# A change to a kernel

A Trainium2 kernel in raw Bass. Each change is traced through the code before it is run; then its result is given, and at the end why.

## The inputs

From the reference program:

~~~python
kernel_name = 'mk_adj_ffn_d1_adj_r2_de0453'
_drawn_inputs = setup_inputs
def setup_inputs(seed: int=0):
    np.random.seed(seed)
    _w = jnp.asarray
    def _rec_inputs():
        import jax
        import jax.numpy as jnp
        _gk = jax.random.key(seed)
        x = -0.000929 + 1 * jax.random.normal(jax.random.fold_in(_gk, 1), (128, 64, 256), jnp.float32)
        _a = jax.random.bernoulli(jax.random.fold_in(_gk, 2), 0.0625, (64, 64))
        adj = _a.astype(jnp.int32)
        return (x, adj)
    x, adj = _rec_inputs()
    def _L0_gnn_setup():
        import jax, jax.numpy as jnp
        import numpy as np
        B, K, DIN, DOUT = (32, 64, 256, 256)
        key = jax.random.key(seed)
        k1, k2, k3, k4 = jax.random.split(key, 4)
        x = jax.random.normal(k1, (B, K, DIN), dtype=jnp.float32)
        adj = jax.random.randint(k2, (K, K), 0, 2, dtype=jnp.int32)
        W = jax.random.normal(k3, (DOUT, 2 * DIN), dtype=jnp.float32) * 0.02
        b = jax.random.normal(k4, (DOUT,), dtype=jnp.float32) * 0.02
        return {'x': x, 'adj': adj, 'W': W, 'b': b}
    _L0_gnn_all = _L0_gnn_setup()
    _L0_gnn_in = {k: v for k, v in _L0_gnn_all.items() if k in ('W', 'b')}
    del _L0_gnn_all
    def _L0_ffn_setup():
        import jax, jax.numpy as jnp
        import numpy as np
        NUM_EXPERTS = 8
        TOP_K = 2
        key = jax.random.key(seed)
        ks = jax.random.split(key, 5)
        B, N, E, H, X = (8, 1024, 256, 384, NUM_EXPERTS)
        s_in = 0.02
        return {'x': jax.random.normal(ks[0], (B, N, E), dtype=jnp.float32), 'Wg': jax.random.normal(ks[1], (E, X), dtype=jnp.float32) * s_in, 'bg': jnp.zeros((X,), dtype=jnp.float32), 'W1': jax.random.normal(ks[2], (X, E, H), dtype=jnp.float32) * (1.0 / np.sqrt(E)), 'b1': jnp.zeros((X, H), dtype=jnp.float32), 'W2': jax.random.normal(ks[3], (X, H, E), dtype=jnp.float32) * (1.0 / np.sqrt(H)), 'b2': jnp.zeros((X, E), dtype=jnp.float32)}
    _L0_ffn_all = _L0_ffn_setup()
    _L0_ffn_in = {k: v for k, v in _L0_ffn_all.items() if k in ('Wg', 'bg', 'W1', 'b1', 'W2', 'b2')}
    del _L0_ffn_all
    return {'x': x, 'adj': adj, 'L0_gnn_W': _L0_gnn_in['W'], 'L0_gnn_b': _L0_gnn_in['b'], 'L0_ffn_Wg': _L0_ffn_in['Wg'], 'L0_ffn_bg': _L0_ffn_in['bg'], 'L0_ffn_W1': _L0_ffn_in['W1'], 'L0_ffn_b1': _L0_ffn_in['b1'], 'L0_ffn_W2': _L0_ffn_in['W2'], 'L0_ffn_b2': _L0_ffn_in['b2']}
def setup_inputs(seed=0):
    import zlib
    import numpy as np
    out = dict(_drawn_inputs(seed))
    spreads = {'L0_ffn_bg': (0.0, 0.1), 'L0_ffn_b1': (0.0, 0.324), 'L0_ffn_b2': (0.0, 0.1)}
    factors = {}
    for name, (base, spread) in spreads.items():
        noise = np.random.default_rng([zlib.crc32(name.encode()), seed]).standard_normal(out[name].shape)
        drawn = base * np.exp(spread * noise) if base else spread * noise
        out[name] = jnp.asarray(drawn.astype(out[name].dtype))
    for name, factor in factors.items():
        out[name] = (out[name] * factor).astype(out[name].dtype)
    return out
~~~

## The kernel

This version passes the check below. Parts that the changes do not touch are left out, as marked.

~~~python
def build(nc, x, adj, adj_t, gnn_wt, gnn_b, wg, bg, w1, b1_t, w2, b2, consts_f, consts_h, out):
    from contextlib import ExitStack
    import concourse.bass as bass
    from concourse import mybir
    F32, F16, BF16 = mybir.dt.float32, mybir.dt.float16, mybir.dt.bfloat16
    I32, U32 = mybir.dt.int32, mybir.dt.uint32
    ALU = mybir.AluOpType
    ACT = mybir.ActivationFunctionType
    AX_X = mybir.AxisListType.X
    ds = bass.ds
    P = 128
    B, NODES, D = x.shape
    TOKENS = B * NODES
    TILES = TOKENS // P
    EXPERTS, _, H = w1.shape
    GROUP = 4
    GROUPS = TILES // GROUP
    DC, HC = D // P, H // P
    EPS = 1e-5
    X_SCALE = 256.0
    W_SCALE = 1024.0
    H_SCALE = 64.0
    OUT_SCALE = H_SCALE * W_SCALE
    BLOCK = 256
    HALVES = BLOCK // P
    LIST_ROWS = TOKENS + BLOCK
    BLOCKS = 2 * TOKENS // BLOCK + EXPERTS
    ZERO_LIST = EXPERTS * LIST_ROWS
    ROWS = ZERO_LIST + BLOCK
    TAIL = 16
    ROW32 = D + TAIL
    ROW16 = 2 * ROW32
    RING = 4 * GROUP
    WCOLS = DC * H
    BRING = 4
    WRING = 4
    WSPARE = 8
    AHEAD = 7
    col = 0
    cols = {}
    for name, n in (("ident", P), ("iota", 2 * GROUP * EXPERTS), ("list_start", GROUP * EXPERTS),
                    ("token", TILES), ("mask", 3), ("mask3", 1), ("block_row", BLOCKS), ("block", BLOCKS),
                    ("whole", EXPERTS * (TOKENS // BLOCK)), ("zero", EXPERTS), ("spare", HALVES), ("landed", BLOCKS),
                    ("euler", GROUP), ("eps", 1)):
        cols[name] = (col, n)
        col += n
    NCF = col
    lists = nc.dram_tensor("lists", [ROWS, ROW32], I32).ap()
    lists16 = lists.bitcast(F16)
    with ExitStack() as ctx:
        def sb(name, shape, dt):
            return ctx.enter_context(nc.sbuf_tensor(name, shape, dt))
        leads = []
        def sem(name, lead=0):
            semaphore = ctx.enter_context(nc.semaphore(name))
            if lead:
                leads.append((semaphore, lead))
            return semaphore
        def lead_of(semaphore):
            return sum(lead for other, lead in leads if other is semaphore)
        bank = [ctx.enter_context(nc.psum_tensor(f"bank{i}", [P, 512], F32)) for i in range(8)]
# ... lines 62 to 67 left out
        X = sb("X", [P, TILES * D], F32)
        cf = sb("cf", [P, NCF], F32)
        ch = sb("ch", [P, 2 * P], F16)
        def const(name):
            a, n = cols[name]
            return cf[:, a:a + n]
# ... lines 74 to 104 left out
        row = sb("row", [P, RING * ROW32], I32)
        row16 = row[:, :].bitcast(F16)
        row_f = row[:, :].bitcast(F32)
# ... lines 108 to 112 left out
        chose2 = sb("chose2", [P, GROUP * 2 * EXPERTS], F32)
        chose = sb("chose", [P, GROUP * EXPERTS], F16)
        chose_g = sb("chose_g", [P, EXPERTS], F32)
        before = sb("before", [P, EXPERTS], F16)
# ... lines 117 to 121 left out
        ge = sb("ge", [P, GROUP], F32)
        gd = sb("gd", [P, GROUP], F32)
        gates = sb("gates", [P, GROUP * 2], F32)
        gate2 = sb("gate2", [P, GROUP * 2 * EXPERTS], F32)
# ... lines 126 to 137 left out
        skip = sb("skip", [P, EXPERTS], F32)
        passed = sb("passed", [P, BLOCKS * EXPERTS], F32)
        skipped = sb("skipped", [P, BLOCKS * EXPERTS], F32)
        owner_f = sb("owner_f", [P, BLOCKS], F32)
        start_f = sb("start_f", [P, 2 * BLOCKS], F32)
        owner = sb("owner", [P, BLOCKS], I32)
        weights_at = sb("weights_at", [P, BLOCKS], I32)
        start = sb("start", [P, BLOCKS], I32)
        list_end = sb("list_end", [P, EXPERTS], I32)
        zeros = sb("zeros", [P, HALVES * ROW32], I32)
        changes = sb("changes", [P, 3 * BLOCKS], F32)
        landed = sb("landed", [P, BLOCKS], I32)
        XCOLS = 2 * DC * BLOCK
        xT = X[:, 0:BRING * XCOLS // 2].bitcast(F16)
        tail = sb("tail", [P, BRING * HALVES * TAIL], I32)
        tail_f = tail[:, :].bitcast(F32)
        HCOLS = 2 * HC * BLOCK
        hf = w_in[:, 0:HCOLS]
        hh = w_in[:, HCOLS:HCOLS + HCOLS // 2].bitcast(F16)
        hl = w_in[:, HCOLS + HCOLS // 2:2 * HCOLS].bitcast(F16)
# ... lines 158 to 165 left out
        s_g0 = sem("s_g0")
        s_gate = sem("s_gate")
        s_tails = sem("s_tails", lead=4)
# ... lines 169 to 203 left out
        s_chose = sem("s_chose", lead=3)
# ... lines 205 to 217 left out
        s_tab = sem("s_tab")
        s_tables = sem("s_tables")
        s_pad = sem("s_pad")
# ... lines 221 to 236 left out
        N_CONST = 6
        def in_loop(s):
            return not isinstance(s, int)
        def has(s, g):
            return in_loop(s) or 0 <= g < GROUPS
        def has_tile(s, t):
            return in_loop(s) or 0 <= t < TILES
        def wait(eng, semaphore, value):
            if not isinstance(value, int) or value > 0:
                eng.wait_ge(semaphore, value + lead_of(semaphore))
        def give_leads(eng, *semaphores):
            for semaphore in semaphores:
                eng.sem_inc(semaphore, lead_of(semaphore))
        def apart(eng, s):
            if in_loop(s):
                eng.sem_inc(s_apart, 1)
        def ring(g):
            return (g % (RING // GROUP)) * GROUP
        block = ctx.enter_context(nc.Block())
        @block.sync
        def _(sp):
            sp.dma_start(X3[:, 0:GROUP, :], x_dram[:, 0:GROUP, :]).then_inc(s_x, 16)
            w1_dram = w1.rearrange("x (c p) h -> p x c h", p=P)
            w2_dram = w2.rearrange("x (c p) h -> p x c h", p=P)
            def w_load(k):
                e, which = k % EXPERTS, k // EXPERTS
                src = (w1_dram, w2_dram)[which][:, e]
                wait(sp, s_wl, k - len(matrix_at) + 1)
                sp.dma_start(matrix_at[k % len(matrix_at)].rearrange("p (c h) -> p c h", h=src.shape[2]),
                             src).then_inc(s_w[k % len(matrix_at)], 16)
            def x_load(g):
                sp.wait_ge(s_x, 16 * g)
                sp.dma_start(X3[:, g * GROUP:(g + 1) * GROUP, :],
                             x_dram[:, g * GROUP:(g + 1) * GROUP, :]).then_inc(s_x, 16)
# ... lines 271 to 275 left out
            def transposes(g):
                wait(sp, s_x1, GROUP * (g + 1))
                sp.dma_start(out_dram[:, ds(g * GROUP, GROUP), :],
                             X3[:, ds(g * GROUP, GROUP), :]).then_inc(s_out, 16)
                for j in range(GROUP):
                    t = g * GROUP + j
                    sp.wait_ge(s_lo2, t + 1)
                    apart(sp, g)
                    wait(sp, s_sp, t - GROUP + 1)
                    apart(sp, g)
                    sp.dma_start_transpose(
                        gT[:, j * 2 * D:(j + 1) * 2 * D].rearrange("p (c t) -> p c t", t=P),
                        row16[:, ds((ring(g) + j) * ROW16, 2 * D)]).then_inc(s_gT[j], 16)
            def load_and_transpose(g):
                sp.wait_ge(s_x, (g + AHEAD) * 16)
                sp.dma_start(X3[:, ds((g + AHEAD) * GROUP, GROUP), :],
                             x_dram[:, ds((g + AHEAD) * GROUP, GROUP), :]).then_inc(s_x, 16)
                transposes(g)
# ... lines 294 to 296 left out
            with sp.Fori(2, GROUPS - AHEAD) as g:
                load_and_transpose(g)
            with sp.Fori(GROUPS - AHEAD, GROUPS) as g:
                transposes(g)
            sp.wait_ge(s_zeros, 2)
            sp.wait_ge(s_tables, 1)
            for e in range(EXPERTS):
                r = sp.value_load(list_end[0:1, e:e + 1], min_val=0, max_val=ROWS - BLOCK)
                sp.dma_start(lists[ds(r, BLOCK), :].rearrange("(p h) c -> p (h c)", h=HALVES),
                             zeros[:, :]).then_inc(s_pad, 16)
            sp.dma_start(lists[ZERO_LIST:ROWS, :].rearrange("(p h) c -> p (h c)", h=HALVES),
                         zeros[:, :]).then_inc(s_pad, 16)
            sp.wait_ge(s_pad, 16 * (EXPERTS + 1))
            sp.wait_ge(s_listed, 1)
            sp.wait_ge(s_tables, 2)
            sp.wait_ge(s_out, 16 * GROUPS)
            def load_rows(n, i):
                b = BRING * n + i
                r = sp.value_load(start[0:1, ds(b, 1)], min_val=0, max_val=ROWS - BLOCK)
                wait(sp, s_hp, HC * (b - BRING + 1))
                sp.dma_start_transpose(
                    xT[:, i * XCOLS:(i + 1) * XCOLS].rearrange("p (c t) -> p c t", t=BLOCK),
                    lists16[ds(r, BLOCK), 0:2 * D]).then_inc(s_xT[i], 16)
            def load_tail(n, i):
                b = BRING * n + i
                r = sp.value_load(start[0:1, ds(b, 1)], min_val=0, max_val=ROWS - BLOCK)
                if in_loop(n):
                    sp.wait_ge(s_part[i % 2], 16 * HALVES * (2 * n - 1 + i // 2))
                sp.dma_start(tail[:, i * HALVES * TAIL:(i + 1) * HALVES * TAIL]
                             .rearrange("p (h c) -> p h c", c=TAIL),
                             lists[ds(r, BLOCK), D:ROW32].rearrange("(h p) c -> p h c", p=P)
                             ).then_inc(s_tail[i], 16)
# ... lines 329 to 341 left out
            for i in range(BRING):
                if i < 2:
                    load_rows(last, i + 2)
                sp.wait_ge(s_part[i % 2], 16 * HALVES * (2 * last - 1 + i // 2))
                load_tail(last, i)
        @block.gpsimd
        def _(pool):
            nc.gpsimd.memset(adjt_i[:, :], 0).then_inc(s_adjz, 1)
            give_leads(pool, s_tails, s_ge)
            pool.wait_ge(s_adjz, 1)
# ... lines 352 to 356 left out
            pool.dma_start(b2s[:, :], b2.rearrange("x e -> (x e)").partition_broadcast(P)).then_inc(s_b12, 16)
            nc.gpsimd.memset(zeros[:, :], 0).then_inc(s_zeros, 1)
            row3 = row[:, :].rearrange("p (t c) -> p t c", c=ROW32)
            nc.gpsimd.memset(row3[:, :, D + 1 + EXPERTS:ROW32], 0)
            pool.wait_ge(s_const, 16 * N_CONST)
            pool.wait_ge(s_zeros, 1)
            nc.gpsimd.tensor_copy(zeros[:, :].rearrange("p (h c) -> p h c", c=ROW32)[:, :, D],
                                  const("spare")).then_inc(s_zeros, 1)
            m = const("mask")
            nc.gpsimd.tensor_copy(bpart[:, 0:D], bb[:, :]).then_inc(s_bias, 1)
            pool.wait_ge(s_bias, 1)
            nc.gpsimd.tensor_tensor(brest[:, 0:D], bb[:, :], bpart[:, 0:D], ALU.subtract).then_inc(s_bias, 1)
            pool.wait_ge(s_bias, 2)
            nc.gpsimd.tensor_copy(bpart[:, D:2 * D], brest[:, 0:D]).then_inc(s_bias, 1)
            pool.wait_ge(s_bias, 3)
            nc.gpsimd.tensor_tensor(brest[:, D:2 * D], brest[:, 0:D], bpart[:, D:2 * D],
                                    ALU.subtract).then_inc(s_bias, 1)
            pool.wait_ge(s_bias, 4)
            nc.gpsimd.tensor_copy(bpart[:, 2 * D:3 * D], brest[:, D:2 * D]).then_inc(s_bias, 1)
            pool.wait_ge(s_bias, 5)
            nc.gpsimd.tensor_scalar(bmask[:, 0:D], bpart[:, 0:D], m[:, 0:1], 1.0, ALU.mult, ALU.mult)
            nc.gpsimd.tensor_scalar(bmask[:, D:2 * D], bpart[:, D:2 * D], m[:, 1:2], 1.0,
                                    ALU.mult, ALU.mult).then_inc(s_bias, 1)
            pool.wait_ge(s_bias, 6)
            nc.gpsimd.tensor_tensor(bmask[:, 0:D], bmask[:, 0:D], bmask[:, D:2 * D], ALU.add).then_inc(s_bias, 1)
            pool.wait_ge(s_bias, 7)
            nc.gpsimd.tensor_scalar(bmask[:, D:2 * D], bpart[:, 2 * D:3 * D], m[:, 2:3], 1.0,
                                    ALU.mult, ALU.mult).then_inc(s_bias, 1)
            pool.wait_ge(s_bias, 8)
            nc.gpsimd.tensor_tensor(bias_rows[:, :], bmask[:, 0:D], bmask[:, D:2 * D], ALU.add).then_inc(s_bias, 1)
            for k in range(2 * EXPERTS):
                e, which = k % EXPERTS, k // EXPERTS
# ... lines 389 to 391 left out
                pool.wait_ge(s_w[k % len(matrix_at)], 16 * (k // len(matrix_at) + 1))
                wait(pool, s_wl, k)
                nc.gpsimd.tensor_scalar(w_sc[:, :], matrix, W_SCALE, 1.0,
                                        ALU.mult, ALU.mult).then_inc(s_wsc, 1)
                pool.wait_ge(s_wsc, k + 1)
                pool.wait_ge(s_wh, k + 1)
                nc.gpsimd.tensor_tensor(lo, w_sc[:, :], hi, ALU.subtract).then_inc(s_wl, 1)
            def exponentials(g):
                wait(pool, s_g0, g)
                pool.wait_ge(s_gap, g + 1)
                nc.gpsimd.tensor_tensor(ge[:, :], const("euler"), gap[:, ds(g * GROUP, GROUP)],
                                        ALU.pow).then_inc(s_ge, 1)
            def tails(g, k):
                n = EXPERTS
                first = k * GROUP * ROW32
                span = slice(first, first + GROUP * ROW32)
                nc.gpsimd.tensor_copy(row[:, span].rearrange("p (t c) -> p t c", c=ROW32)[:, :, D],
                                      cf[:, ds(g * GROUP + cols["token"][0], GROUP)])
                pool.wait_ge(s_g0, g + 1)
                nc.gpsimd.tensor_tensor(gates[:, GROUP:2 * GROUP], gates[:, 0:GROUP], ge[:, :],
                                        ALU.mult).then_inc(s_gate, 1)
                wait(pool, s_chose, g + 1)
                pool.wait_ge(s_gate, 2 * g + 1)
                g4 = gate2[:, :].rearrange("p (t r e) -> p t r e", r=2, e=n)
                nc.gpsimd.tensor_tensor(g4, chose2[:, :].rearrange("p (t r e) -> p t r e", r=2, e=n),
                                        gates[:, :].rearrange("p (r t) -> p t r", r=2).unsqueeze(3)
                                        .to_broadcast([P, GROUP, 2, n]), ALU.mult).then_inc(s_gate, 1)
                pool.wait_ge(s_gate, 2 * g + 2)
                nc.gpsimd.tensor_tensor(
                    row_f[:, span].rearrange("p (t c) -> p t c", c=ROW32)[:, :, D + 1:D + 1 + n],
                    g4[:, :, 0, :], g4[:, :, 1, :], ALU.add).then_inc(s_tails, 1)
            def scatters(g, k, half):
                if half == 0:
                    wait(pool, s_tails, g + 1)
                    apart(pool, g)
                    pool.wait_ge(s_place, g + 1)
                    apart(pool, g)
                for j in range(half * GROUP // 2, (half + 1) * GROUP // 2):
                    slot = k * GROUP + j
                    for r in range(2):
                        pool.indirect_dma_start(
                            out=lists,
                            out_offset=bass.IndirectOffsetOnAxis(
                                ap=place[:, 2 * slot + r:2 * slot + r + 1], axis=0),
                            in_=row[:, slot * ROW32:(slot + 1) * ROW32], in_offset=None,
                        ).then_inc(s_scat[k], 16)
            NR = RING // GROUP
            PER = 16 * 2 * GROUP
            def scattered(n, k):
                pool.wait_ge(s_scat[k], PER * (n + 1))
                pool.sem_inc(s_free, 1)
            def turn(g, k, before_this, last=False):
                scatters(g, k, 0)
                if before_this is not None:
                    scattered(before_this, (k - 1) % NR)
                if not last:
                    exponentials(g + 1)
                scatters(g, k, 1)
                if not last:
                    tails(g + 1, (k + 1) % NR)
            exponentials(0)
            tails(0, 0)
            for k in range(NR):
                turn(k, k, 0 if k else None)
            with pool.Fori(1, GROUPS // NR - 1) as n:
                for k in range(NR):
                    turn(n * NR + k, k, n if k else n - 1)
            n = GROUPS // NR - 1
            for k in range(NR):
                turn(n * NR + k, k, n if k else n - 1, last=k == NR - 1)
            pool.wait_ge(s_scat[NR - 1], PER * (GROUPS // NR))
            pool.sem_inc(s_listed, 1)
            pool.dma_start(out[TOKENS:TOKENS + BLOCK, :].rearrange("(p h) d -> p h d", h=HALVES),
                           zeros[:, :].bitcast(F32).rearrange("p (h c) -> p h c", c=ROW32)[:, :, 0:D]
                           ).then_inc(s_spare, 16)
            pool.wait_ge(s_spare, 16)
            pool.wait_ge(s_out, 16 * GROUPS)
            pool.wait_ge(s_tables, 3)
            def add_results(n, i):
                b, k = BRING * n + i, i % 2
                if in_loop(n):
                    before = pool.value_load(landed[0:1, ds(b, 1)], min_val=1, max_val=16 * HALVES * BLOCKS)
                else:
                    before = 16 * HALVES * ((b + 1) // 2)
                pool.wait_ge(s_tail[i], 16 * (n + 1))
                wait(pool, s_part[1 - k], before)
                apart(pool, n)
                pool.wait_ge(s_y, HALVES * (b + 1))
                apart(pool, n)
                for h in range(HALVES):
                    at = (i * HALVES + h) * TAIL
                    pool.indirect_dma_start(
                        out=out,
                        out_offset=bass.IndirectOffsetOnAxis(ap=tail[:, at:at + 1], axis=0),
                        in_=y[:, (k * HALVES + h) * D:(k * HALVES + h + 1) * D], in_offset=None,
                        compute_op=ALU.add, bounds_check=TOKENS + BLOCK - 1,
                    ).then_inc(s_part[k], 16)
            for i in range(BRING):
                add_results(0, i)
            with pool.Fori(1, BLOCKS // BRING) as n:
                for i in range(BRING):
                    add_results(n, i)
            for k in range(2):
                pool.wait_ge(s_part[k], 16 * HALVES * (BLOCKS // 2))
        @block.scalar
        def _(act):
            act.dma_start(cf[:, :], consts_f).then_inc(s_const, 16)
            act.dma_start(ch[:, :], consts_h).then_inc(s_const, 16)
            act.dma_start(gw[:, :].rearrange("p (c o) -> p c o", o=D),
# ... lines 501 to 505 left out
            def step(s, j):
                tau = GROUP * s + j
                if has_tile(s, tau):
                    k = j
                    src = X[:, ds(tau * D, D)]
                    wait(act, s_nm1, s + 1)
                    wait(act, s_lo1, tau - 3)
                    wait(act, s_nbp, tau - 3)
                    nc.scalar.activation(xf1[:, k * D:(k + 1) * D], src, ACT.Identity,
                                         bias=nm1[:, ds(tau, 1)], scale=rs1[:, ds(tau, 1)])
                    nc.scalar.activation(xn1[:, k * 2 * D:k * 2 * D + D], src, ACT.Identity,
                                         bias=nm1[:, ds(tau, 1)], scale=rs1[:, ds(tau, 1)]).then_inc(s_hi1, 1)
                if has_tile(s, tau - 3):
                    k = (j + 1) % 2
                    act.wait_ge(s_nbp, tau - 2)
                    wait(act, s_gnn, tau - 4)
                    nc.scalar.activation(z[:, k * 2 * D:(k + 1) * 2 * D], ps_nb[k][:, :], ACT.Copy,
                                         scale=1.0 / X_SCALE).then_inc(s_z, 1)
                if has_tile(s, tau - 11):
# ... lines 525 to 527 left out
                    src = X[:, ds(t * D, D)]
                    wait(act, s_nm2, g + 1)
                    wait(act, s_lo2, t - 1)
                    wait(act, s_free, g - RING // GROUP + 1)
                    nc.scalar.activation(xf2[:, k * D:(k + 1) * D], src, ACT.Identity,
                                         bias=nm2[:, ds(t, 1)], scale=rs2[:, ds(t, 1)])
                    nc.scalar.activation(row16[:, ds((ring(g) + jj) * ROW16, D)], src, ACT.Identity,
                                         bias=nm2[:, ds(t, 1)], scale=rs2[:, ds(t, 1)]).then_inc(s_hi2, 1)
                for when, g, mv, sd, mv_ready, sd_ready in ((0, s + 1, mv1, sd1, s_mv1, s_sd1),
                                                            (1, s - 2, mv2, sd2, s_mv2, s_sd2)):
                    if j == when and has(s, g):
                        wait(act, mv_ready, g + 1)
                        nc.scalar.activation(sd[:, :], mv[:, 1:2 * GROUP:2], ACT.Sqrt,
                                             bias=const("eps"), scale=1.0 / X_SCALE ** 2).then_inc(sd_ready, 1)
# ... lines 542 to 553 left out
            def gelus(b, k):
                act.reg_load(experts[k], owner[0:1, ds(b, 1)])
                e = act.snap(experts[k], donate=False, min_val=0, max_val=EXPERTS - 1)
                for c in range(HC):
                    act.wait_ge(s_hp, HC * b + c + 1)
                    wait(act, s_hl, HC * (b - 2) + c + 1)
                    a = (k * HC + c) * BLOCK
                    nc.scalar.activation(hf[:, a:a + BLOCK], ps_h[k][c][:, 0:BLOCK], ACT.Gelu,
                                         bias=b1s[:, ds(e * HC + c, 1)],
                                         scale=1.0 / (X_SCALE * W_SCALE)).then_inc(s_gelu, 1)
            def weigh(n, i):
                b, k = BRING * n + i, i % 2
                e = act.snap(experts[k], donate=False, min_val=0, max_val=EXPERTS - 1)
                act.wait_ge(s_tail[i], 16 * (n + 1))
                wait(act, s_part[k], 16 * HALVES * (2 * n + i // 2))
                act.wait_ge(s_yp, b + 1)
                for h in range(HALVES):
                    nc.scalar.activation(
                        y[:, (k * HALVES + h) * D:(k * HALVES + h + 1) * D], ps_y[k][:, h * D:(h + 1) * D],
                        ACT.Identity, bias=const("zero")[:, 0:1],
                        scale=tail_f[:, ds(e + ((i * HALVES + h) * TAIL + 1), 1)]).then_inc(s_y0, 1)
# ... lines 575 to 657 left out
            def owner_weights(b, k):
                pe.reg_load(w_at[k], weights_at[0:1, ds(b, 1)])
            def base(k):
                return pe.snap(w_at[k], donate=False, min_val=0, max_val=(EXPERTS - 1) * WCOLS)
# ... lines 662 to 703 left out
        def _(dve):
# ... lines 705 to 707 left out
            def set_up():
# ... lines 709 to 716 left out
                NW = DC * EXPERTS
# ... lines 718 to 724 left out
                v.tensor_scalar(deg_rows[:, :], ps_place[:, 0:P], const("mask3"), None, ALU.mult).then_inc(s_deg, 1)
            def cut_weights(k):
                e, which = k % EXPERTS, k // EXPERTS
                dve.wait_ge(s_w[k % len(matrix_at)], 16 * (k // len(matrix_at) + 1))
                v.tensor_scalar((w1h, w2h)[which][:, e * WCOLS:(e + 1) * WCOLS], matrix_at[k % len(matrix_at)],
                                W_SCALE, None, ALU.mult).then_inc(s_wh, 1)
            def inverse(g, sd, rs, sd_ready, rs_ready, now):
                dve.wait_ge(sd_ready, now)
                v.reciprocal(rs[:, ds(g * GROUP, GROUP)], sd[:, :]).then_inc(rs_ready, 1)
            def shifts(g, mv, rs, nm, rs_ready, nm_ready, now):
                dve.wait_ge(rs_ready, now)
                v.scalar_tensor_tensor(
                    out=nm[:, ds(g * GROUP, GROUP)], in0=mv[:, 0:2 * GROUP:2], scalar=-1.0,
                    in1=rs[:, ds(g * GROUP, GROUP)], op0=ALU.mult, op1=ALU.mult).then_inc(nm_ready, 1)
            def aggregate(g, stat, mv, bn_ready, bn_now, mv_ready, nm_ready, now):
                if in_loop(now) or now > 0:
                    dve.wait_ge(nm_ready, now)
                dve.wait_ge(bn_ready, bn_now)
                apart(dve, g)
                for i in range(GROUP):
                    last = v.bn_aggr(mv[:, 2 * i:2 * i + 2], stat[:, 6 * i:6 * i + 6])
                last.then_inc(mv_ready, 1)
            def step(s, j, ahead):
# ... lines 748 to 776 left out
                if has_tile(s, tau - 5):
                    k = (j + 1) % 2
                    xt = X[:, ds((tau - 5) * D, D)]
                    dve.wait_ge(s_gnn, now)
                    v.tensor_tensor(xt, ps_gnn[k][:, 0:D], xt, ALU.add).then_inc(s_x1, 1)
                if j == 0 and has(s, s - 5):
                    best_gates(slot)
# ... lines 784 to 791 left out
                if has_tile(s, tau + 8):
# ... lines 793 to 795 left out
                    if jj == 0:
                        wait(dve, s_mv1, ahead)
                        apart(dve, s)
                    v.bn_stats(stat1[:, jj * 6:jj * 6 + 6], X[:, ds((tau + 8) * D, D)]).then_inc(s_bn1, 1)
# ... lines 800 to 817 left out
                    shifts(s - 2, mv2, rs2, nm2, s_rs2, s_nm2, slot)
                if has_tile(s, tau - 12):
                    g, k = s - 3, j % 2
                    a = (ring(g) + j) * ROW16
                    dve.wait_ge(s_hi2, now)
                    v.tensor_tensor(row16[:, ds(a + D, D)], xf2[:, k * D:(k + 1) * D],
                                    row16[:, ds(a, D)], ALU.subtract).then_inc(s_lo2, 1)
                if choosing:
                    either(s - 4, slot)
                if j == 3 and has(s, s + 2):
                    aggregate(s + 2, stat1, mv1, s_bn1, GROUP * (s + 3), s_mv1, s_nm1, ahead)
                if j == 0 and has(s, s - 2):
                    aggregate(s - 2, stat2, mv2, s_bn2, now, s_mv2, s_nm2, slot)
            n = EXPERTS
            def best_scores(g, slot):
                dve.wait_ge(s_score, slot)
                apart(dve, g)
                for i in range(GROUP):
                    last = v.max(best[:, 8 * i:8 * i + 8], score[:, n * i:n * (i + 1)])
                last.then_inc(s_best, 1)
            def best_indices(g, slot):
                dve.wait_ge(s_best, slot)
                apart(dve, g)
                for i in range(GROUP):
                    last = v.max_index(best_i[:, 8 * i:8 * i + 8], best[:, 8 * i:8 * i + 8],
                                       score[:, n * i:n * (i + 1)])
                last.then_inc(s_best_i, 1)
            def indices_as_floats(g, slot):
                b3 = best[:, :].rearrange("p (t k) -> p t k", k=8)
                v.tensor_tensor(gap[:, ds(g * GROUP, GROUP)], b3[:, :, 1], b3[:, :, 0],
                                ALU.subtract).then_inc(s_gap, 1)
                dve.wait_ge(s_best_i, slot)
                v.tensor_copy(best_f[:, :].rearrange("p (t r) -> p t r", r=2),
                              best_i[:, :].rearrange("p (t k) -> p t k", k=8)[:, :, 0:2]).then_inc(s_best_f, 1)
            def one_hot(g, slot):
                dve.wait_ge(s_best_f, slot)
                dve.wait_ge(s_tails, slot)
                v.tensor_tensor(chose2[:, :].rearrange("p (q e) -> p q e", e=n),
                                const("iota").rearrange("p (q e) -> p q e", e=n),
                                best_f[:, :].unsqueeze(2).to_broadcast([P, 2 * GROUP, n]),
                                ALU.is_equal).then_inc(s_chose2, 1)
            def either(g, slot):
                dve.wait_ge(s_chose2, slot)
                c4 = chose2[:, :].rearrange("p (t r e) -> p t r e", r=2, e=n)
                v.tensor_tensor(chose[:, :].rearrange("p (t e) -> p t e", e=n),
                                c4[:, :, 0, :], c4[:, :, 1, :], ALU.add).then_inc(s_chose, 1)
            def group_counts(g, slot):
                dve.wait_ge(s_chose, slot)
                v.tensor_reduce(chose_g[:, :], chose[:, :].rearrange("p (t e) -> p e t", e=n),
                                AX_X, ALU.add).then_inc(s_chose_g, 1)
            def gate_divisors(slot):
                dve.wait_ge(s_ge, slot)
                v.tensor_scalar(gd[:, :], ge[:, :], 1.0, OUT_SCALE, ALU.add, ALU.mult).then_inc(s_gd, 1)
            def best_gates(slot):
                dve.wait_ge(s_gd, slot)
                v.reciprocal(gates[:, 0:GROUP], gd[:, :]).then_inc(s_g0, 1)
            def expert_places(slot):
                dve.wait_ge(s_pp, slot)
                v.tensor_tensor(place_e[:, :], ps_place[:, 0:GROUP * n], const("list_start"),
                                ALU.add).then_inc(s_place_e, 1)
            def add_counts(slot):
                dve.wait_ge(s_chose_g, slot)
                v.tensor_tensor(before[:, :], before[:, :], chose_g[:, :], ALU.add)
            def chosen_places(slot):
                dve.wait_ge(s_place_e, slot)
                v.tensor_tensor(place2[:, :].rearrange("p (t r e) -> p t r e", r=2, e=n),
                                chose2[:, :].rearrange("p (t r e) -> p t r e", r=2, e=n),
                                place_e[:, :].rearrange("p (t e) -> p t e", e=n).unsqueeze(2)
                                .to_broadcast([P, GROUP, 2, n]), ALU.mult).then_inc(s_place2, 1)
            def sum_places(slot):
                dve.wait_ge(s_place2, slot)
                v.tensor_reduce(place_f[:, :], place2[:, :].rearrange("p (q e) -> p q e", e=n), AX_X,
                                ALU.add).then_inc(s_place_f, 1)
            def write_places(g, slot):
                dve.wait_ge(s_place_f, slot)
                v.tensor_copy(place[:, ds(2 * ring(g), 2 * GROUP)], place_f[:, :]).then_inc(s_place, 1)
# ... lines 894 to 909 left out
            dve.wait_ge(s_b12, 32)
            v.tensor_scalar(b2s[:, :], b2s[:, :], OUT_SCALE, None, ALU.mult).then_inc(s_b2, 1)
            dve.wait_ge(s_b2, 1)
            most = TOKENS // BLOCK
            dve.wait_ge(s_cntp, 1)
            v.tensor_copy(count[:, :], ps_place[:, 0:n]).then_inc(s_tab, 1)
            dve.wait_ge(s_tab, 1)
            v.tensor_tensor(list_end[:, :], count[:, :], const("list_start")[:, 0:n], ALU.add).then_inc(s_tables, 1)
            v.tensor_tensor(full[:, :].rearrange("p (e k) -> p e k", k=most),
                            count[:, :].unsqueeze(2).to_broadcast([P, n, most]),
                            const("whole").rearrange("p (e k) -> p e k", k=most), ALU.is_gt).then_inc(s_tab, 1)
            dve.wait_ge(s_tab, 2)
            v.tensor_reduce(nblk[:, :], full[:, :].rearrange("p (e k) -> p e k", k=most), AX_X,
                            ALU.add).then_inc(s_tab, 1)
            dve.wait_ge(s_tab, 3)
            v.tensor_tensor_scan(cum[:, :], nblk[:, :], const("zero"), 0.0, ALU.add, ALU.add).then_inc(s_tab, 1)
            v.tensor_scalar(skip[:, :], nblk[:, :], -float(BLOCK), float(LIST_ROWS), ALU.mult,
                            ALU.add).then_inc(s_tab, 1)
            dve.wait_ge(s_tab, 5)
            p3 = passed[:, :].rearrange("p (b e) -> p b e", e=n)
            v.tensor_tensor(p3, cum[:, :].unsqueeze(1).to_broadcast([P, BLOCKS, n]),
                            const("block").unsqueeze(2).to_broadcast([P, BLOCKS, n]),
                            ALU.is_le).then_inc(s_tab, 1)
            dve.wait_ge(s_tab, 6)
            v.tensor_tensor(skipped[:, :].rearrange("p (b e) -> p b e", e=n), p3,
                            skip[:, :].unsqueeze(1).to_broadcast([P, BLOCKS, n]), ALU.mult).then_inc(s_tab, 1)
            v.tensor_reduce(owner_f[:, :], p3, AX_X, ALU.add).then_inc(s_tab, 1)
            dve.wait_ge(s_tab, 7)
            v.tensor_reduce(start_f[:, 0:BLOCKS], skipped[:, :].rearrange("p (b e) -> p b e", e=n), AX_X,
                            ALU.add).then_inc(s_tab, 1)
            dve.wait_ge(s_tab, 8)
            v.tensor_scalar(owner[:, :], owner_f[:, :], float(EXPERTS - 1), None, ALU.min).then_inc(s_tab, 1)
            dve.wait_ge(s_tab, 10)
            v.tensor_scalar(weights_at[:, :], owner[:, :], float(WCOLS), None, ALU.mult).then_inc(s_tab, 1)
            v.tensor_tensor(start_f[:, BLOCKS:2 * BLOCKS], start_f[:, 0:BLOCKS], const("block_row"),
                            ALU.add).then_inc(s_tab, 1)
            dve.wait_ge(s_tab, 12)
            v.tensor_scalar(start[:, :], start_f[:, BLOCKS:2 * BLOCKS], float(ZERO_LIST), None,
                            ALU.min).then_inc(s_tables, 1)
            c0, c1, c2 = (changes[:, i * BLOCKS:(i + 1) * BLOCKS] for i in range(3))
            v.memset(c0[:, 0:1], 1.0)
            v.tensor_tensor(c0[:, 1:BLOCKS], owner_f[:, 1:BLOCKS], owner_f[:, 0:BLOCKS - 1], ALU.subtract)
            v.tensor_scalar(c1, owner_f[:, :], float(EXPERTS), None, ALU.is_ge).then_inc(s_tab, 1)
            dve.wait_ge(s_tab, 13)
            v.tensor_tensor(c2, c0, c1, ALU.max).then_inc(s_tab, 1)
            dve.wait_ge(s_tab, 14)
            v.tensor_scalar(c0, c2, 1.0, 16.0 * HALVES, ALU.min, ALU.mult).then_inc(s_tab, 1)
            dve.wait_ge(s_tab, 15)
            v.tensor_tensor(landed[:, :], c0, const("landed"), ALU.add).then_inc(s_tables, 1)
            experts = {}
            def cut(b, k):
                if not (isinstance(b, int) and b == 0):
                    experts[1 - k] = dve.value_load(owner[0:1, ds(b - 1, 1)], min_val=0, max_val=EXPERTS - 1)
                for c in range(HC):
                    a = (k * HC + c) * BLOCK
                    dve.wait_ge(s_gelu, HC * b + c + 1)
                    wait(dve, s_yp, b - 1)
                    v.tensor_scalar(hh[:, a:a + BLOCK], hf[:, a:a + BLOCK], H_SCALE, None,
                                    ALU.mult).then_inc(s_hh, 1)
                    dve.wait_ge(s_hh, HC * b + c + 1)
                    v.scalar_tensor_tensor(out=hl[:, a:a + BLOCK], in0=hf[:, a:a + BLOCK],
                                           scalar=H_SCALE, in1=hh[:, a:a + BLOCK],
                                           op0=ALU.mult, op1=ALU.subtract).then_inc(s_hl, 1)
            def results(n, i):
                b, k = BRING * n + i, i % 2
                e = experts[k]
                for h in range(HALVES):
                    yh = y[:, (k * HALVES + h) * D:(k * HALVES + h + 1) * D]
                    dve.wait_ge(s_y0, HALVES * b + h + 1)
                    v.scalar_tensor_tensor(
                        out=yh, in0=b2s[:, ds(e * D, D)], scalar=tail_f[:, ds(e + ((i * HALVES + h) * TAIL + 1), 1)],
                        in1=yh, op0=ALU.mult, op1=ALU.add).then_inc(s_y, 1)
            dve.wait_ge(s_tables, 2)
            cut(0, 0)
            for i in range(1, BRING):
# ... lines 985 to 992 left out
def host_constants(tokens, experts, group, block):
# ... lines 994 to 996 left out
    blocks = 2 * tokens // block + experts
    list_rows = tokens + block
    def rows(a):
        return np.broadcast_to(np.asarray(a, np.float32).reshape(1, -1), (p, np.size(a)))
    parts = [
        np.eye(p, dtype=np.float32),
        rows(np.tile(np.arange(experts), 2 * group)),
        rows(np.tile(np.arange(experts) * list_rows, group)),
        (np.arange(tiles)[None, :] * p + np.arange(p)[:, None]).astype(np.float32),
        (np.arange(p)[:, None] == np.arange(3)[None, :]).astype(np.float32),
        (np.arange(p)[:, None] < 3).astype(np.float32),
        rows(np.arange(blocks) * block),
        rows(np.arange(blocks)),
        rows(np.tile(np.arange(tokens // block) * block, experts)),
        rows(np.zeros(experts)),
        (tokens + np.arange(p)[:, None] * (block // p) + np.arange(block // p)[None, :]).astype(np.float32),
        rows(16 * (block // p) * ((np.arange(blocks) - 1) // 2)),
        rows(np.e * np.ones(group)),
        np.full((p, 1), 1e-5 / 256.0 ** 2, np.float32),
    ]
    below = (np.arange(p)[:, None] < np.arange(p)[None, :]).astype(np.float16)
    return (np.ascontiguousarray(np.concatenate(parts, 1)),
            np.ascontiguousarray(np.concatenate([below, np.ones((p, p), np.float16)], 1)))
def kernel(x, adj, L0_gnn_W, L0_gnn_b, L0_ffn_Wg, L0_ffn_bg, L0_ffn_W1, L0_ffn_b1, L0_ffn_W2, L0_ffn_b2):
    import concourse.bacc as bacc
    import numpy as np
# ... lines 1023 to 1026 left out
    experts, _, h = w1.shape
# ... lines 1028 to 1033 left out
        "b1_t": b1.reshape(experts, h // 128, 128).transpose(2, 0, 1).reshape(128, -1),
        "w2": np.asarray(L0_ffn_W2), "b2": np.asarray(L0_ffn_b2),
        "consts_f": consts_f, "consts_h": consts_h,
    }
    arrays = {k: np.ascontiguousarray(a) for k, a in arrays.items()}
    nc = bacc.Bacc("TRN2", target_bir_lowering=False, num_devices=1)
    args = {k: nc.dram_tensor(f"in_{k}", a.shape, mybir.dt.from_np(a.dtype), kind="ExternalInput").ap()
            for k, a in arrays.items()}
    tokens = x.shape[0] * x.shape[1]
    out = nc.dram_tensor("out_x", [tokens + 256, x.shape[2]], mybir.dt.float32, kind="ExternalOutput").ap()
    build(nc, **args, out=out)
    result = run_bass_kernel_spmd(nc, [{f"in_{k}": a for k, a in arrays.items()}], core_ids=[0])
    return result.results[0]["out_x"][:tokens].reshape(x.shape)
~~~

## The check

Each version is built for the chip and then run in the instruction-level simulator with its race detector on. The run must end, and the outputs must be finite and agree with the reference within bounds. A version can fail by a data race, a semaphore race, a deadlock, NaN or inf, wrong values, a read of memory that it has not written, or a refusal by the build. The simulator fills memory that was never written with NaN and refuses most reads of bytes that still belong to an earlier tile.

## Change 1, to the kernel above

~~~diff
--- before.py
+++ after.py
@@ -26,7 +26,7 @@
     LIST_ROWS = TOKENS + BLOCK
     BLOCKS = 2 * TOKENS // BLOCK + EXPERTS
     ZERO_LIST = EXPERTS * LIST_ROWS
-    ROWS = ZERO_LIST + BLOCK
+    ROWS = ZERO_LIST + 2 * BLOCK
     TAIL = 16
     ROW32 = D + TAIL
     ROW16 = 2 * ROW32
@@ -35,12 +35,13 @@
     BRING = 4
     WRING = 4
     WSPARE = 8
+    LATE = 13
     AHEAD = 7
     col = 0
     cols = {}
     for name, n in (("ident", P), ("iota", 2 * GROUP * EXPERTS), ("list_start", GROUP * EXPERTS),
-                    ("token", TILES), ("mask", 3), ("mask3", 1), ("block_row", BLOCKS), ("block", BLOCKS),
-                    ("whole", EXPERTS * (TOKENS // BLOCK)), ("zero", EXPERTS), ("spare", HALVES), ("landed", BLOCKS),
+                    ("token", TILES), ("mask", 3), ("mask3", 1), ("block_row", BLOCKS), ("block", BLOCKS), ("zeros_at", BLOCKS),
+                    ("whole", EXPERTS * (TOKENS // BLOCK)), ("zero", EXPERTS), ("spare", 2 * HALVES), ("landed", BLOCKS),
                     ("euler", GROUP), ("eps", 1)):
         cols[name] = (col, n)
         col += n
@@ -144,8 +145,8 @@
         weights_at = sb("weights_at", [P, BLOCKS], I32)
         start = sb("start", [P, BLOCKS], I32)
         list_end = sb("list_end", [P, EXPERTS], I32)
-        zeros = sb("zeros", [P, HALVES * ROW32], I32)
-        changes = sb("changes", [P, 3 * BLOCKS], F32)
+        zeros = sb("zeros", [P, 2 * HALVES * ROW32], I32)
+        changes = sb("changes", [P, 2 * BLOCKS], F32)
         landed = sb("landed", [P, BLOCKS], I32)
         XCOLS = 2 * DC * BLOCK
         xT = X[:, 0:BRING * XCOLS // 2].bitcast(F16)
@@ -252,6 +253,25 @@
                 eng.sem_inc(s_apart, 1)
         def ring(g):
             return (g % (RING // GROUP)) * GROUP
+        def tails(eng, ops, g, k):
+            n = EXPERTS
+            first = k * GROUP * ROW32
+            span = slice(first, first + GROUP * ROW32)
+            ops.tensor_copy(row[:, span].rearrange("p (t c) -> p t c", c=ROW32)[:, :, D],
+                                  cf[:, ds(g * GROUP + cols["token"][0], GROUP)])
+            eng.wait_ge(s_g0, g + 1)
+            ops.tensor_tensor(gates[:, GROUP:2 * GROUP], gates[:, 0:GROUP], ge[:, :],
+                                    ALU.mult).then_inc(s_gate, 1)
+            wait(eng, s_chose, g + 1)
+            eng.wait_ge(s_gate, 2 * g + 1)
+            g4 = gate2[:, :].rearrange("p (t r e) -> p t r e", r=2, e=n)
+            ops.tensor_tensor(g4, chose2[:, :].rearrange("p (t r e) -> p t r e", r=2, e=n),
+                                    gates[:, :].rearrange("p (r t) -> p t r", r=2).unsqueeze(3)
+                                    .to_broadcast([P, GROUP, 2, n]), ALU.mult).then_inc(s_gate, 1)
+            eng.wait_ge(s_gate, 2 * g + 2)
+            ops.tensor_tensor(
+                row_f[:, span].rearrange("p (t c) -> p t c", c=ROW32)[:, :, D + 1:D + 1 + n],
+                g4[:, :, 0, :], g4[:, :, 1, :], ALU.add).then_inc(s_tails, 1)
         block = ctx.enter_context(nc.Block())
         @block.sync
         def _(sp):
@@ -303,10 +323,12 @@
             for e in range(EXPERTS):
                 r = sp.value_load(list_end[0:1, e:e + 1], min_val=0, max_val=ROWS - BLOCK)
                 sp.dma_start(lists[ds(r, BLOCK), :].rearrange("(p h) c -> p (h c)", h=HALVES),
-                             zeros[:, :]).then_inc(s_pad, 16)
-            sp.dma_start(lists[ZERO_LIST:ROWS, :].rearrange("(p h) c -> p (h c)", h=HALVES),
-                         zeros[:, :]).then_inc(s_pad, 16)
-            sp.wait_ge(s_pad, 16 * (EXPERTS + 1))
+                             zeros[:, 0:HALVES * ROW32]).then_inc(s_pad, 16)
+            sp.dma_start(lists[ZERO_LIST:ZERO_LIST + BLOCK, :].rearrange("(p h) c -> p (h c)", h=HALVES),
+                         zeros[:, 0:HALVES * ROW32]).then_inc(s_pad, 16)
+            sp.dma_start(lists[ZERO_LIST + BLOCK:ROWS, :].rearrange("(p h) c -> p (h c)", h=HALVES),
+                         zeros[:, HALVES * ROW32:2 * HALVES * ROW32]).then_inc(s_pad, 16)
+            sp.wait_ge(s_pad, 16 * (EXPERTS + 2))
             sp.wait_ge(s_listed, 1)
             sp.wait_ge(s_tables, 2)
             sp.wait_ge(s_out, 16 * GROUPS)
@@ -398,28 +420,11 @@
                 nc.gpsimd.tensor_tensor(lo, w_sc[:, :], hi, ALU.subtract).then_inc(s_wl, 1)
             def exponentials(g):
                 wait(pool, s_g0, g)
+                if not in_loop(g) and g > LATE:
+                    wait(pool, s_tails, g)
                 pool.wait_ge(s_gap, g + 1)
                 nc.gpsimd.tensor_tensor(ge[:, :], const("euler"), gap[:, ds(g * GROUP, GROUP)],
                                         ALU.pow).then_inc(s_ge, 1)
-            def tails(g, k):
-                n = EXPERTS
-                first = k * GROUP * ROW32
-                span = slice(first, first + GROUP * ROW32)
-                nc.gpsimd.tensor_copy(row[:, span].rearrange("p (t c) -> p t c", c=ROW32)[:, :, D],
-                                      cf[:, ds(g * GROUP + cols["token"][0], GROUP)])
-                pool.wait_ge(s_g0, g + 1)
-                nc.gpsimd.tensor_tensor(gates[:, GROUP:2 * GROUP], gates[:, 0:GROUP], ge[:, :],
-                                        ALU.mult).then_inc(s_gate, 1)
-                wait(pool, s_chose, g + 1)
-                pool.wait_ge(s_gate, 2 * g + 1)
-                g4 = gate2[:, :].rearrange("p (t r e) -> p t r e", r=2, e=n)
-                nc.gpsimd.tensor_tensor(g4, chose2[:, :].rearrange("p (t r e) -> p t r e", r=2, e=n),
-                                        gates[:, :].rearrange("p (r t) -> p t r", r=2).unsqueeze(3)
-                                        .to_broadcast([P, GROUP, 2, n]), ALU.mult).then_inc(s_gate, 1)
-                pool.wait_ge(s_gate, 2 * g + 2)
-                nc.gpsimd.tensor_tensor(
-                    row_f[:, span].rearrange("p (t c) -> p t c", c=ROW32)[:, :, D + 1:D + 1 + n],
-                    g4[:, :, 0, :], g4[:, :, 1, :], ALU.add).then_inc(s_tails, 1)
             def scatters(g, k, half):
                 if half == 0:
                     wait(pool, s_tails, g + 1)
@@ -447,10 +452,10 @@
                 if not last:
                     exponentials(g + 1)
                 scatters(g, k, 1)
-                if not last:
-                    tails(g + 1, (k + 1) % NR)
+                if not last and (in_loop(g) or g + 1 < LATE):
+                    tails(pool, nc.gpsimd, g + 1, (k + 1) % NR)
             exponentials(0)
-            tails(0, 0)
+            tails(pool, nc.gpsimd, 0, 0)
             for k in range(NR):
                 turn(k, k, 0 if k else None)
             with pool.Fori(1, GROUPS // NR - 1) as n:
@@ -461,7 +466,7 @@
                 turn(n * NR + k, k, n if k else n - 1, last=k == NR - 1)
             pool.wait_ge(s_scat[NR - 1], PER * (GROUPS // NR))
             pool.sem_inc(s_listed, 1)
-            pool.dma_start(out[TOKENS:TOKENS + BLOCK, :].rearrange("(p h) d -> p h d", h=HALVES),
+            pool.dma_start(out[TOKENS:TOKENS + 2 * BLOCK, :].rearrange("(p h) d -> p h d", h=2 * HALVES),
                            zeros[:, :].bitcast(F32).rearrange("p (h c) -> p h c", c=ROW32)[:, :, 0:D]
                            ).then_inc(s_spare, 16)
             pool.wait_ge(s_spare, 16)
@@ -484,7 +489,7 @@
                         out=out,
                         out_offset=bass.IndirectOffsetOnAxis(ap=tail[:, at:at + 1], axis=0),
                         in_=y[:, (k * HALVES + h) * D:(k * HALVES + h + 1) * D], in_offset=None,
-                        compute_op=ALU.add, bounds_check=TOKENS + BLOCK - 1,
+                        compute_op=ALU.add, bounds_check=TOKENS + 2 * BLOCK - 1,
                     ).then_inc(s_part[k], 16)
             for i in range(BRING):
                 add_results(0, i)
@@ -824,6 +829,8 @@
                                     row16[:, ds(a, D)], ALU.subtract).then_inc(s_lo2, 1)
                 if choosing:
                     either(s - 4, slot)
+                if j == 0 and not in_loop(s) and LATE <= s - 5 < GROUPS:
+                    tails(dve, v, s - 5, (s - 5) % (RING // GROUP))
                 if j == 3 and has(s, s + 2):
                     aggregate(s + 2, stat1, mv1, s_bn1, GROUP * (s + 3), s_mv1, s_nm1, ahead)
                 if j == 0 and has(s, s - 2):
@@ -944,18 +951,16 @@
             v.tensor_tensor(start_f[:, BLOCKS:2 * BLOCKS], start_f[:, 0:BLOCKS], const("block_row"),
                             ALU.add).then_inc(s_tab, 1)
             dve.wait_ge(s_tab, 12)
-            v.tensor_scalar(start[:, :], start_f[:, BLOCKS:2 * BLOCKS], float(ZERO_LIST), None,
+            v.tensor_tensor(start[:, :], start_f[:, BLOCKS:2 * BLOCKS], const("zeros_at"),
                             ALU.min).then_inc(s_tables, 1)
-            c0, c1, c2 = (changes[:, i * BLOCKS:(i + 1) * BLOCKS] for i in range(3))
+            c0, c1 = (changes[:, i * BLOCKS:(i + 1) * BLOCKS] for i in range(2))
             v.memset(c0[:, 0:1], 1.0)
-            v.tensor_tensor(c0[:, 1:BLOCKS], owner_f[:, 1:BLOCKS], owner_f[:, 0:BLOCKS - 1], ALU.subtract)
-            v.tensor_scalar(c1, owner_f[:, :], float(EXPERTS), None, ALU.is_ge).then_inc(s_tab, 1)
+            v.tensor_tensor(c0[:, 1:BLOCKS], owner_f[:, 1:BLOCKS], owner_f[:, 0:BLOCKS - 1],
+                            ALU.subtract).then_inc(s_tab, 1)
             dve.wait_ge(s_tab, 13)
-            v.tensor_tensor(c2, c0, c1, ALU.max).then_inc(s_tab, 1)
+            v.tensor_scalar(c1, c0, 1.0, 16.0 * HALVES, ALU.min, ALU.mult).then_inc(s_tab, 1)
             dve.wait_ge(s_tab, 14)
-            v.tensor_scalar(c0, c2, 1.0, 16.0 * HALVES, ALU.min, ALU.mult).then_inc(s_tab, 1)
-            dve.wait_ge(s_tab, 15)
-            v.tensor_tensor(landed[:, :], c0, const("landed"), ALU.add).then_inc(s_tables, 1)
+            v.tensor_tensor(landed[:, :], c1, const("landed"), ALU.add).then_inc(s_tables, 1)
             experts = {}
             def cut(b, k):
                 if not (isinstance(b, int) and b == 0):
@@ -1007,9 +1012,11 @@
         (np.arange(p)[:, None] < 3).astype(np.float32),
         rows(np.arange(blocks) * block),
         rows(np.arange(blocks)),
+        rows(experts * list_rows + np.arange(blocks) % 2 * block),
         rows(np.tile(np.arange(tokens // block) * block, experts)),
         rows(np.zeros(experts)),
         (tokens + np.arange(p)[:, None] * (block // p) + np.arange(block // p)[None, :]).astype(np.float32),
+        (tokens + block + np.arange(p)[:, None] * (block // p) + np.arange(block // p)[None, :]).astype(np.float32),
         rows(16 * (block // p) * ((np.arange(blocks) - 1) // 2)),
         rows(np.e * np.ones(group)),
         np.full((p, 1), 1e-5 / 256.0 ** 2, np.float32),
@@ -1040,7 +1047,7 @@
     args = {k: nc.dram_tensor(f"in_{k}", a.shape, mybir.dt.from_np(a.dtype), kind="ExternalInput").ap()
             for k, a in arrays.items()}
     tokens = x.shape[0] * x.shape[1]
-    out = nc.dram_tensor("out_x", [tokens + 256, x.shape[2]], mybir.dt.float32, kind="ExternalOutput").ap()
+    out = nc.dram_tensor("out_x", [tokens + 2 * 256, x.shape[2]], mybir.dt.float32, kind="ExternalOutput").ap()
     build(nc, **args, out=out)
     result = run_bass_kernel_spmd(nc, [{f"in_{k}": a for k, a in arrays.items()}], core_ids=[0])
     return result.results[0]["out_x"][:tokens].reshape(x.shape)
~~~

### Trace

1. Hunks in order.
 - `ROWS` grows by BLOCK; `LATE = 13`; constants gain `zeros_at` (72 columns), and `spare` goes from 2 to 4.
 - `zeros` doubles to 4 rows per partition; `changes` shrinks to two parts.
 - `tails` becomes a function of engine, used by GpSimd and VectorE; it touches row, gates, gate2, s_gate and s_tails.
 - Sync pads use half of `zeros`; one DMA is added, and the s_pad wait becomes 16*10.
 - `exponentials` waits on s_tails for g > 13; `turn` skips tails from group 13; `step` on VectorE runs them.
 - Spare output rows double and `bounds_check` grows with them.
 - `start` takes a minimum with `zeros_at`; `c1`, the term that marked blocks past the lists, is gone from `landed`.
 - Host constants and `out_x` follow.

2. Sizes. TOKENS = 8192, TILES = 64, GROUPS = 16, NR = 4, BLOCKS = 72, LIST_ROWS = 8448, ZERO_LIST = 67584. Host parts run block_row, block, zeros_at, whole, zero, spare (2+2), landed, which matches `cols`. The copy into `zeros` column D is [P, 4] from [P, 4]. Spare output is 512 rows as (p h) with h = 4, against 4 rows of 256 columns in `zeros`. SBUF grows by 2176 + 296 - 288 = 2184 bytes; the total cannot be formed from the printed lines.

3. Pads. Eight pads plus two zero lists make 10 DMAs, and the wait is 16*(8+2) = 160. Both halves of `zeros` are written before `sp.wait_ge(s_zeros, 2)`. Tail indices reach at most 8192+511, and `bounds_check=TOKENS + 2 * BLOCK - 1` is 8703. These close.

4. Which groups' tails run where? GpSimd runs tails(0), then g+1 in turns 0..3, then the loop n = 1, 2 (turns 4..11), giving tails up to 12. Turn 12 has g+1 = 13, not below LATE, so it skips. VectorE takes s-5 = 13, 14, 15 at s = 18, 19, 20. A looped s must satisfy the unguarded `has(s, s + 2)`, so s <= 13 there, and 18..20 must be plain integers. `best_gates` at `j == 0` already needs s up to 20. Each group gets its tails once.

5. Counts. After group 12, s_gate is 26 and s_tails is 4+13 = 17. VectorE's tails(13) waits for s_gate 27, then 28, each met by its own preceding operation. Could GpSimd's last increments be unordered with these? `one_hot` has `dve.wait_ge(s_tails, slot)`; with lead 4, slot s for group s-4 means tails through s-5. one_hot(13) therefore follows tails(12), whose last operation follows s_gate 26. Increments by two engines are thus ordered.

6. Does VectorE wait on itself for ever? one_hot(14) waits for tails(13). Both are in step 18, tails at `j == 0`. The j at which one_hot and `choosing` fall is left out in step. If one_hot came at j 0 before tails, there would be a deadlock; nothing printed shows this, so it remains a residual risk.

7. Buffers. Row slot of group 13 is 1, last scattered for group 9. ScalarE's `wait(act, s_free, g - RING // GROUP + 1)` is 10 for group 13, reached only after group 9's scatters; VectorE's lo2 waits s_hi2 before tails. That orders the reuse of column D.
 `ge`: exponentials(14) now waits for s_tails 14+4, after tails(13) has read it. exponentials(13) follows scatters(12), which waited for tails(12). tails(13) reads `ge` after best_gates, whose s_gd chain passed `dve.wait_ge(s_ge, slot)`.
 `gates`: best_gates(14) comes after tails(13) on VectorE, with s_tails waited in between by one_hot. `gate2` is covered the same way. The first `tensor_copy` carries no increment; later operations wait on s_gate and GpSimd waits on s_tails, so the FIFO engine reports its last operation last. All operands are SBUF tensors starting at partition 0, so no quadrant mismatch arises.

8. s_tab. The values run: count 1, full 2, nblk 3, cum 4, skip 5, passed 6, skipped 7, owner_f 8, start_f 9, owner 10, weights 11, sum 12. The subtraction now gives 13, c1 14; the waits are 13 and 14. The memset of c0 precedes the subtraction on the same queue. `tensor_tensor` with min on fp32 in and int32 out has values below 2^24, which the Trainium skill calls exact.

9. What must `landed` order now? add(b) waits on the other parity through b-1 if the owner changes, else through b-3. Same parity is ordered by ScalarE: `wait(act, s_part[k], 16 * HALVES * (2 * n + i // 2))` then s_y0, s_y. Within one expert, token rows are distinct. From a padded block to the next expert, the owner changes. From the last real block to the first zero block, owner_f goes to 8, a change. Two adjacent zero blocks have difference 0, so their adds may overlap; they need different spare rows.

10. Do they get them? With T = sum of nblk, block b >= T has start_f + block_row = 8*8448 - 256T + 256b = ZERO_LIST + 256(b-T). The minimum is with ZERO_LIST + 256*(b%2).
 T = 68: b = 68 gives +0, 69 gives +256, 70 gives +0, 71 gives +256. Adjacent blocks differ.
 T = 67: b = 67 gives min(0, 256) = +0, and b = 68 gives min(256, 0) = +0. Both read the first zero list, so both add to rows 8192..8447. landed[68] = 32*33 = 1056 counts odd blocks 1..65 only; block 67 is not covered. The s_y and s_part[0] waits of block 68 do not name it either.
 So odd T of 65, 67 or 69 leaves two accumulating DMAs on the same rows unordered; the Trainium skill's DMA page says nothing holds the bytes between an accumulate's read and its write. T = 71 leaves a single zero block. The values added are zeros, so the result itself stays right.

11. Which T occurs? T is the sum of ceil(count/256), between 64 and 71, and depends on the routing of the drawn inputs. The printed lines do not give the counts. Even T or 71 closes the matter; otherwise a data race follows.

12. Weighing. The move of tails is closed by the s_tails waits in one_hot and exponentials, apart from the unseen j. The riskiest access is the pair of adds at blocks T and T+1 when T is odd: a data race B, dependent on the inputs. For even T, `const("zeros_at")` separates neighbours and ScalarE's s_part wait separates blocks two apart. The forecast leans slightly to a pass, with B as the main alternative and D behind it.

Verdict before the run: it passes the check (chance of passing: 60 in 100).

### Result

The version failed with a data race.

~~~text
RaceCondition: Single-core race (core 0)
READ(out_x) without proper synchronization with prior op WRITE(out_x) that updates s_part1 to 1072, but this READ only waited on s_part1 >= 1056. Both are SDMA packets (numbered per (queue, engine) ring, over the whole run, in the order their producers registered them): prior is packet #269 on SWDGE queue 0 (qPoolDynamic) engine 0; current is packet #271 on SWDGE queue 0 (qPoolDynamic) engine 0: same ring (engine 0), but no packet from #269 up to (not including) #271 carries DMB, and a bit on the later packet itself orders nothing before it. Remedy: DMB on the earlier packet (or one between th [cut]
Prior Instruction I-1733 :  PL DMACopy out=[dt.float32@out_x_set:[[256, 8704], [1, 256]]] in=[dt.float32@xf1_set+512:[[1024, 128], [1, 256]], dt.int32@tail_set+96:[[128, 128], [1, 1]], R[Pool_val_8703_1731]] queue=qPoolDynamic mode=Copy oob_is_err=True cce_op=AluOpType.add single_packet=False ant_dge_precooked=False  update:S[s_part1]+=16
Current Instruction I-1649 :  PL DMACopy out=[dt.float32@out_x_set:[[256, 8704], [1, 256]]] in=[dt.float32@xf1_set:[[1024, 128], [1, 256]], dt.int32@tail_set:[[128, 128], [1, 1]], R[Pool_val_8703_1647]] queue=qPoolDynamic mode=Copy oob_is_err=True cce_op=AluOpType.add single_packet=False ant_dge_precooked=False  update:S[s_part0]+=16
~~~

## Trying a fix

Step 10 found this: the 1072 is block 67's first half on `s_part1`, the 1056 is block 68's `landed` wait, so T = 67. The repair must select spare rows by block parity from block T onward; the message's remedy is cut.

~~~diff
--- before.py
+++ after.py
@@ -24,7 +24,7 @@
     BLOCK = 256
     HALVES = BLOCK // P
-    LIST_ROWS = TOKENS + BLOCK
+    LIST_ROWS = TOKENS + 2 * BLOCK
     BLOCKS = 2 * TOKENS // BLOCK + EXPERTS
-    ZERO_LIST = EXPERTS * LIST_ROWS
+    ZERO_LIST = EXPERTS * LIST_ROWS - BLOCK
     ROWS = ZERO_LIST + 2 * BLOCK
     TAIL = 16
@@ -1001,5 +1001,5 @@
     tiles = tokens // p
     blocks = 2 * tokens // block + experts
-    list_rows = tokens + block
+    list_rows = tokens + 2 * block
     def rows(a):
         return np.broadcast_to(np.asarray(a, np.float32).reshape(1, -1), (p, np.size(a)))
@@ -1013,5 +1013,5 @@
         rows(np.arange(blocks) * block),
         rows(np.arange(blocks)),
-        rows(experts * list_rows + np.arange(blocks) % 2 * block),
+        rows(experts * list_rows - block + np.arange(blocks) % 2 * block),
         rows(np.tile(np.arange(tokens // block) * block, experts)),
         rows(np.zeros(experts)),
~~~

Block T now computes 8*8704 = ZERO_LIST + 256, so the minimum always yields the parity choice in `zeros_at`; neighbours differ and equal parity waits on `s_part`. Real starts stay below ZERO_LIST, and the last list with its pad ends there at most. Only `lists` in DRAM grows, and values stay exact in fp32. A left-out use of the old stride, or a hidden fault, is the remaining risk and looks small. Chance of passing: 90 in 100.

The patched version passed the check.

The run confirms that the race is gone with these lines; the patched version was not run on a chip. It cures the fault for the check: no wait is added, and the cost is 1792 more rows of `lists`. "must select spare rows by block parity" is too strong: ordering each block from T onward after its predecessor would also do.

## Why change 1 failed

The rule that decides: on one ring an accumulate's read is not ordered after an earlier accumulate's write unless a semaphore wait, an explicit GpSimd drain or a barrier comes between them, without one of these nothing is ordered across engines either, and by the Trainium skill's DMA page a write that lands between an accumulate's read and its write is lost. The message applies the same rule to the ring.

Before the change, `c1` with `ALU.max` made each block past the lists wait for its predecessor, so one zero list was enough. By the code, the addends are zeros and `[:tokens]` drops these rows.

On a chip. Only the checker objects to this; by the code and the pages no harm to the result on a chip follows (not run).

The trace in hindsight. Steps 9 and 10 reached the real cause. The step that went wrong is 12: "The forecast leans slightly to a pass", after step 11 left the parity of T open. Nothing printed favoured even T enough to rest a forecast of a pass on it. The counts sum to 16384 = 64·256, so T − 64 is the total padding in blocks. If the eight remainders are taken as evenly spread, T centres on 68, and 67 with 69 together come out about as likely as 68. The printed inputs fix T, but it cannot be counted by hand; what could be seen is that `zeros_at` keys on b%2 while the lists end at an arbitrary T, so the new scheme was not sound by construction.

Step 6's possible deadlock did not occur: the move of `tails` stands unchanged in the patched version, which ended its run. Three counts hold on recounting: 160 for `s_pad`, 8703, and `s_tab` 13 and 14.

To carry over. When a wait is dropped because neighbouring blocks are said to use alternating buffers, check the choice at an odd and an even starting block: a `min` of a running offset and a parity offset need not alternate. If safety hangs on a count set by the data and nothing bounds that count to the safe values, the scheme is not sound, even if some inputs pass.
